# A change to a kernel

A Trainium2 kernel in Tile for eight cores. Each change is traced through the code before it is run; then its result is given, and at the end why.

## The inputs

From the reference program:

~~~python
kernel_name = 'mk_decoder_preln_d1_seqx_r8_fc74ea'
~~~

The reference program's inputs, by name, type and shape, before any split over the cores:

~~~text
x: bfloat16 [128, 64, 128]
ctx_1024: bfloat16 [128, 64, 128]
L0_attn_Wqkv: bfloat16 [128, 3072]
L0_attn_Wo: bfloat16 [1024, 128]
L0_attn_bo: bfloat16 [128]
L0_xattn_Wq: bfloat16 [128, 128]
L0_xattn_Wk: bfloat16 [128, 128]
L0_xattn_Wv: bfloat16 [128, 128]
L0_xattn_Wo: bfloat16 [128, 128]
L0_ffn_gate_w: bfloat16 [16, 128]
L0_ffn_gate_b: bfloat16 [16]
L0_ffn_We1: bfloat16 [16, 128, 64]
L0_ffn_be1: bfloat16 [16, 64]
L0_ffn_We2: bfloat16 [16, 64, 128]
L0_ffn_be2: bfloat16 [16, 128]
L0_ffn_We3: bfloat16 [16, 128, 64]
L0_ffn_be3: bfloat16 [16, 64]
L0_ffn_ws1: bfloat16 [128, 128]
L0_ffn_bs1: bfloat16 [128]
L0_ffn_ws2: bfloat16 [128, 128]
L0_ffn_bs2: bfloat16 [128]
L0_ffn_ws3: bfloat16 [128, 128]
L0_ffn_bs3: bfloat16 [128]
~~~

## The kernel

This version passes the check below.

~~~python
import math
import ml_dtypes
import numpy as np
from concourse import bass, mybir
from concourse.kernels.custom_comms.operand import get_peer_info
from concourse.libnrt import ArmIdentity
F32 = mybir.dt.float32
BF16 = mybir.dt.bfloat16
ACT = mybir.ActivationFunctionType
ALU = mybir.AluOpType
AX = mybir.AxisListType
NCORES = 8
NH = 2
HB = 8
HT = 512
NJ = 4
NEG = -1.0e9
SAFE = 311.0
def input_shard_spec():
    ax = ("core_a", "core_b", "hbm")
    return {"x": (ax, None, None), "ctx_1024": (ax, None, None)}
def _consts():
    bf = ml_dtypes.bfloat16
    p = np.arange(128)
    ident = np.eye(128, dtype=np.float32)
    pool = np.zeros((128, 16), np.float32)
    pool[p, (p // 64) * 8 + (p % 64) // 8] = 1.0 / 64.0
    hm = np.zeros((128, 4), np.float32)
    hm[p, (p // 8) % 4] = 1.0
    same = (p[:, None] // 8 == p[None, :] // 8).astype(np.float32)
    later = np.where(np.arange(64)[None, :] > (p % 64)[:, None], NEG, 0.0)
    seen = (np.arange(64)[None, :] >= (p % 64)[:, None]).astype(np.float32)
    ca = np.concatenate([ident, pool, hm, same, later, seen], axis=1).astype(bf)
    lm = np.zeros((128, 8, 2, 64), np.float32)
    for k in range(64):
        lm[k, :, :, k] = 1.0
    for h in range(16):
        lm[64 + h, h // 2, h % 2, :] = 1.0
    cm = np.zeros((128, 8, 64), np.float32)
    q = np.arange(64)
    cm[:64] = np.where(q[:, None] > q[None, :], NEG, 0.0)[:, None, :]
    cb = np.concatenate([lm.reshape(128, 1024)] + [cm.reshape(128, 512)] * NH, axis=1).astype(bf)
    ce = np.zeros((128, 8, 2, 64), np.float32)
    for e in range(16):
        ce[e, e // 2, e % 2, :] = 1.0
    return ca, cb, ce.reshape(128, 1024).astype(bf)
def kernel(tc, ins, outs):
    nc = tc.nc
    ins = {k: v[tuple(slice(None) for _ in v.shape)] for k, v in ins.items()}
    out = outs[0][:, :, :].flatten().rearrange("(r h j p d) -> r h p j d", r=NCORES, h=NH, j=NJ, p=128)
    ca_np, cb_np, ce_np = _consts()
    ca_d = nc.inline_tensor(ca_np, name="cst_a")
    cb_d = nc.inline_tensor(cb_np, name="cst_b")
    ce_d = nc.inline_tensor(ce_np, name="cst_e")
    from contextlib import ExitStack
    with ExitStack() as es:
        cp = es.enter_context(tc.tile_pool(name="const", bufs=1))
        wp = es.enter_context(tc.tile_pool(name="work", bufs=2))
        pw = es.enter_context(tc.tile_pool(name="pwarm", bufs=1, space=bass.MemoryType.PSUM))
        pp = es.enter_context(tc.tile_pool(name="psum", bufs=7, space=bass.MemoryType.PSUM))
        def ps(dtype=F32):
            return pp.tile([128, 512 if dtype == F32 else 1024], dtype, tag="ps", name="ps")
        def ct(shape, dtype, name):
            return cp.tile(shape, dtype, name=name)
        def wt(shape, dtype, name):
            return wp.tile(shape, dtype, name=name)
        xr = ins["x"].flatten().rearrange("(h j p d) -> h p j d", h=NH, j=NJ, p=128)
        cr = ins["ctx_1024"].flatten().rearrange("(h j p d) -> h p j d", h=NH, j=NJ, p=128)
        xin = [ct([128, NJ, 128], BF16, f"xin{h}") for h in range(NH)]
        cin = [ct([128, NJ, 128], BF16, f"cin{h}") for h in range(NH)]
        ca = ct([128, 404], BF16, "ca")
        cb = ct([128, 2048], BF16, "cb")
        wqkv = ct([128, 3072], BF16, "wqkv")
        ce = ct([128, 1024], BF16, "ce")
        wo = ct([128, 8, 128], BF16, "wo")
        xw = ct([128, 4, 128], BF16, "xw")
        we1 = ct([128, 16, 64], BF16, "we1")
        we3 = ct([128, 16, 64], BF16, "we3")
        we2 = ct([128, 8, 128], BF16, "we2")
        ws1 = ct([128, 128], BF16, "ws1")
        ws3 = ct([128, 128], BF16, "ws3")
        ws2 = ct([128, 128], BF16, "ws2")
        gw = ct([16, 128], BF16, "gw")
        gb = ct([128, 16], BF16, "gb")
        bo = ct([1, 128], BF16, "bo")
        b13 = ct([18, 128], BF16, "b13")
        b2a = ct([128, 128], BF16, "b2a")
        nc.sync.dma_start(xin[0][:], xr[0])
        nc.scalar.preload_act_table_set("natural_log_exp_and_others")
        nc.scalar.dma_start(ca[:], ca_d[:, :])
        nc.sync.dma_start(wqkv[:, 0:1024], ins["L0_attn_Wqkv"][:, 0:1024])
        nc.scalar.dma_start(wqkv[:, 1024:2048], ins["L0_attn_Wqkv"][:, 1024:2048])
        nc.sync.dma_start(xin[1][:], xr[1])
        nc.sync.dma_start(wqkv[:, 2048:3072], ins["L0_attn_Wqkv"][:, 2048:3072])
        nc.sync.dma_start(wo[:], ins["L0_attn_Wo"].rearrange("(h p) d -> p h d", p=128))
        nc.gpsimd.dma_start(bo[:], ins["L0_attn_bo"].rearrange("(o d) -> o d", o=1))
        nc.gpsimd.dma_start(xw[:, 1, :], ins["L0_xattn_Wk"][:, :])
        nc.gpsimd.dma_start(xw[:, 2, :], ins["L0_xattn_Wv"][:, :])
        nc.gpsimd.dma_start(xw[:, 0, :], ins["L0_xattn_Wq"][:, :])
        nc.gpsimd.dma_start(xw[:, 3, :], ins["L0_xattn_Wo"][:, :])
        nc.sync.dma_start(cin[0][:], cr[0])
        nc.sync.dma_start(cin[1][:], cr[1])
        nc.sync.dma_start(cb[:], cb_d[:, :])
        nc.sync.dma_start(we1[:], ins["L0_ffn_We1"].rearrange("e d i -> d e i"))
        nc.sync.dma_start(we3[:], ins["L0_ffn_We3"].rearrange("e d i -> d e i"))
        nc.sync.dma_start(we2[:], ins["L0_ffn_We2"].rearrange("(a b) i d -> (b i) a d", b=2))
        nc.sync.dma_start(ws1[:], ins["L0_ffn_ws1"][:, :])
        nc.sync.dma_start(ws3[:], ins["L0_ffn_ws3"][:, :])
        nc.sync.dma_start(ws2[:], ins["L0_ffn_ws2"][:, :])
        nc.sync.dma_start(gw[:], ins["L0_ffn_gate_w"][:, :])
        nc.sync.dma_start(gb[:], ins["L0_ffn_gate_b"].rearrange("(o d) -> o d", o=1).broadcast_to([128, 16]))
        nc.vector.memset(b2a[:], 0.0)
        nc.sync.dma_start(ce[:], ce_d[:, :])
        nc.sync.dma_start(b13[0:8, :], ins["L0_ffn_be1"].rearrange("(a b) i -> a (b i)", b=2))
        nc.sync.dma_start(b13[8:16, :], ins["L0_ffn_be3"].rearrange("(a b) i -> a (b i)", b=2))
        nc.sync.dma_start(b13[16:17, :], ins["L0_ffn_bs1"].rearrange("(o d) -> o d", o=1))
        nc.sync.dma_start(b13[17:18, :], ins["L0_ffn_bs3"].rearrange("(o d) -> o d", o=1))
        nc.sync.dma_start(b2a[0:16, :], ins["L0_ffn_be2"][:, :])
        nc.sync.dma_start(b2a[16:17, :], ins["L0_ffn_bs2"].rearrange("(o d) -> o d", o=1))
        ident = ca[:, 0:128]
        poolm = ca[:, 128:144]
        ones = ct([1, 128], BF16, "ones")
        nc.vector.memset(ones[:], 1.0)
        mhalf = ct([128, NJ], F32, "mhalf")
        nc.vector.memset(mhalf[:], -0.5)
        vaug = [ct([128, HB, 8, 18], BF16, f"vaug{h}") for h in range(NH)]
        vapad = [ct([128, 8, HB, 32], BF16, f"vapad{h}") for h in range(NH)]
        cta = [ct([128, HT], BF16, f"cta{h}") for h in range(NH)]
        for h in range(NH):
            nc.gpsimd.memset(vapad[h][:].bitcast(F32), 0.0)
            nc.gpsimd.memset(vaug[h][:].bitcast(F32), 0.0)
            nc.gpsimd.memset(vaug[h][0:64, :, :, 8:9], 1.0)
            nc.gpsimd.memset(vaug[h][64:128, :, :, 17:18], 1.0)
            nc.gpsimd.memset(cta[h][:].bitcast(F32), 0.0)
            nc.gpsimd.memset(cta[h][0:17, :], 1.0)
        wqT = ct([128, 8, 128], BF16, "wqT")
        wkT = ct([128, 8, 128], BF16, "wkT")
        xwT = ct([128, 4, 128], BF16, "xwT")
        gwT = ct([128, 16], BF16, "gwT")
        same = ca[:, 148:276]
        later = ca[:, 276:340]
        seen = ca[:, 340:404]
        gsum = ct([128, 1], F32, "gsum")
        kmax = ct([64, 1], F32, "kmax")
        bnd = ct([128, 2], BF16, "bnd")
        nc.vector.memset(bnd[:], 0.0)
        negm = ct([128, 80], BF16, "negm")
        nc.vector.memset(negm[:], 0.0)
        bmax = ct([1, 2], F32, "bmax")
        safe = ct([1, 1], mybir.dt.int32, "safe")
        b13T = ct([128, 18], F32, "b13T")
        def wprep_x():
            t = ps(BF16)
            for k in range(4):
                nc.tensor.transpose(t[:, k * 128:(k + 1) * 128], xw[:, k, :], ident)
            nc.scalar.copy(xwT[:], t[:, 0:512].rearrange("p (a b) -> p a b", a=4))
        def wprep_a():
            for dst, off in ((wqT, 0), (wkT, 1024)):
                t = ps(BF16)
                for k in range(8):
                    nc.tensor.transpose(t[:, k * 128:(k + 1) * 128], wqkv[:, off + k * 128: off + (k + 1) * 128], ident)
                nc.scalar.copy(dst[:], t[:].rearrange("p (a b) -> p a b", a=8))
        def wprep_f():
            t = ps(BF16)
            nc.tensor.transpose(t[:, 0:16], gw[:], ident[0:16, 0:16])
            nc.tensor.transpose(t[:, 32:50], b13[:], ident[0:18, 0:18])
            nc.vector.tensor_copy(gwT[:], t[:, 0:16])
            nc.vector.tensor_copy(b13T[:], t[:, 32:50])
        def layernorm(src, name, on_pool=False):
            st = wt([128, NJ, 6], F32, "st")
            mv = wt([128, NJ, 2], F32, "mv")
            for j in range(NJ):
                nc.vector.bn_stats(st[:, j, :], src[:, j, :])
            for j in range(NJ):
                nc.vector.bn_aggr(mv[:, j, :], st[:, j, :])
            rs = wt([128, NJ], F32, "rs")
            ve = wt([128, NJ], F32, "ve")
            nc.vector.tensor_scalar(ve[:], mv[:, :, 1], 1e-5, None, op0=ALU.add)
            if on_pool:
                nc.gpsimd.tensor_tensor(rs[:], ve[:], mhalf[:], op=ALU.pow)
            else:
                lv = wt([128, NJ], F32, "lv")
                nc.scalar.activation(lv[:], ve[:], ACT.Ln)
                nc.scalar.activation(rs[:], lv[:], ACT.Exp, scale=-0.5)
            xn = wt([128, NJ, 128], BF16, name)
            for j in range(NJ):
                nc.vector.tensor_scalar(xn[:, j, :], src[:, j, :], mv[:, j, 0:1], rs[:, j:j + 1],
                                        op0=ALU.subtract, op1=ALU.mult)
            return xn
        def transpose4(xn, name, engine):
            t = ps(BF16)
            for j in range(NJ):
                nc.tensor.transpose(t[:, j * 128:(j + 1) * 128], xn[:, j, :], ident)
            o = wt([128, HT], BF16, name)
            if engine == "act":
                nc.scalar.copy(o[:], t[:, 0:512])
            else:
                nc.vector.tensor_copy(o[:], t[:, 0:512])
            return o
        S = [dict() for _ in range(NH)]
        wbank = pw.tile([128, 512], F32, name="wbank")
        zero = ct([128, 512], BF16, "zero")
        nc.vector.memset(zero[:].bitcast(F32), 0.0)
        def warm(src=None, n=1):
            src = zero[:] if src is None else src
            if len(src.shape) > 2:
                names = "abcde"[:len(src.shape) - 1]
                src = src.rearrange("p " + " ".join(names) + " -> p (" + " ".join(names) + ")")
            for _ in range(n):
                nc.tensor.matmul(wbank[:], lhsT=zero[:, 0:128], rhs=src, start=True, stop=True)
        def ctx_prep(h):
            cT = transpose4(cin[h], "ctxT", "act")
            kt = ps()
            nc.tensor.matmul(kt[:], lhsT=xwT[:, 1, :], rhs=cT[:], start=True, stop=True)
            ks = wt([128, HT], BF16, "ks")
            nc.scalar.copy(ks[:], kt[:])
            sq = wt([128, HT], BF16, "ksq")
            nc.gpsimd.tensor_tensor(sq[:], ks[:], ks[:], op=ALU.mult)
            S[h]["sq"] = sq
            km = wt([128, HB, 4, 64], BF16, "km")
            for m in range(4):
                nc.vector.tensor_scalar(km[:, :, m, :], ks[:].rearrange("p (b t) -> p b t", b=HB),
                                        ca[:, 144 + m:145 + m], None, op0=ALU.mult)
            for half in range(2):
                vp = ps()
                for bb in range(4):
                    b = half * 4 + bb
                    for h2 in range(2):
                        nc.tensor.matmul(vp[h2 * 64:(h2 + 1) * 64, bb * 128:(bb + 1) * 128],
                                         lhsT=cT[:, b * 64:(b + 1) * 64], rhs=xwT[:, 2, :], start=True, stop=True)
                for h2 in range(2):
                    src = vp[h2 * 64:(h2 + 1) * 64, :].rearrange("p (b c t d) -> p (b c) t d", b=4, c=8, t=2)[:, :, h2, :]
                    dst = vaug[h][h2 * 64:(h2 + 1) * 64, half * 4:half * 4 + 4, :, h2 * 9:h2 * 9 + 8].rearrange(
                        "p b c d -> p (b c) d")
                    nc.scalar.copy(dst, src)
            S[h]["km"] = km
        flag = [None]
        def bound():
            bp = ps()
            nc.tensor.matmul(bp[:, 0:128], lhsT=xwT[:, 0, :], rhs=xwT[:, 0, :], start=True, stop=True)
            gm = wt([128, 128], F32, "gram")
            nc.vector.tensor_tensor(gm[:], bp[:, 0:128], same, op=ALU.mult)
            nc.vector.tensor_reduce(gsum[:], gm[:], axis=AX.X, op=ALU.add, apply_absolute_value=True)
            nc.gpsimd.tensor_copy(bnd[:, 0:1], gsum[:])
            yield
            kk = ps()
            for h in range(NH):
                nc.tensor.matmul(kk[32 * h:32 * h + 32, :], lhsT=same.rearrange("p (h d) -> p h d", d=4)[:, :, 0],
                                 rhs=S[h]["sq"][:], start=True, stop=True, tile_position=(0, 32 * h))
            nc.vector.tensor_reduce(kmax[:], kk[0:64, :], axis=AX.X, op=ALU.max)
            nc.gpsimd.tensor_copy(bnd[0:64, 1:2], kmax[:])
            yield
            t = ps(BF16)
            for c in range(2):
                nc.tensor.transpose(t[0:1, c * 128:(c + 1) * 128], bnd[:, c:c + 1], ident)
            nc.vector.tensor_reduce(bmax[:], t[0:1, 0:256].rearrange("p (c n) -> p c n", c=2), axis=AX.X, op=ALU.max)
            nc.vector.tensor_scalar(safe[:], bmax[:, 0:1], bmax[:, 1:2], SAFE, op0=ALU.mult, op1=ALU.is_le)
            flag[0] = nc.values_load(safe[:], engines=[mybir.EngineType.PE, mybir.EngineType.DVE], min_val=0, max_val=1)
        def row_max(h, qT, km):
            for j in range(NJ):
                mx = wt([128, 16], F32, "rmax")
                for g in range(4):
                    r = slice(32 * g, 32 * g + 32)
                    sc = ps()
                    for b2 in range(2):
                        b = 2 * j + b2
                        nc.tensor.matmul(sc[b2 * 64:(b2 + 1) * 64, 0:256], lhsT=qT[r, b * 64:(b + 1) * 64],
                                         rhs=km[r, b].rearrange("p m k -> p (m k)"), start=True, stop=True,
                                         tile_position=(32 * g, 64 * b2))
                    d = wt([128, 4, 64], F32, "rsc")
                    nc.vector.tensor_tensor(d[:], sc[:, 0:256].rearrange("p (m k) -> p m k", m=4),
                                            later.unsqueeze(1).broadcast_to([128, 4, 64]), op=ALU.add)
                    nc.vector.tensor_reduce(mx[:, 4 * g:4 * g + 4], d[:], axis=AX.X, op=ALU.max)
                nc.vector.tensor_scalar(negm[:, 64:80], mx[:], -1.0, None, op0=ALU.mult)
                t = ps(BF16)
                nc.tensor.transpose(t[0:80, 0:128], negm[:], ident)
                c = 1024 + h * 512 + j * 128
                nc.vector.tensor_copy(cb[64:80, c:c + 128], t[64:80, 0:128])
        def attn(h):
            xn = layernorm(xin[h], "xn")
            yield
            xT = transpose4(xn, "xnT", "act")
            pt = ps()
            for j in range(NJ):
                nc.tensor.matmul(pt[:, j * 16:(j + 1) * 16], lhsT=xn[:, j, :], rhs=poolm, start=True, stop=True)
            P = wt([128, 64], BF16, "P")
            nc.vector.tensor_copy(P[:], pt[:, 0:64])
            warm(xT[:])
            yield
            ap_ = ps()
            for k in range(8):
                nc.tensor.matmul(ap_[:, k * 64:(k + 1) * 64], lhsT=wqkv[:, k * 128:(k + 1) * 128], rhs=P[:],
                                 start=True, stop=True)
            ag = wt([128, 8, 64], BF16, "ag")
            nc.scalar.copy(ag[:], ap_[:].rearrange("p (a b) -> p a b", a=8))
            warm(xT[:])
            yield
            def proj(w, nm, engines):
                dst = wt([128, HB, 8, 2, 8], BF16, nm)
                banks = [ps(), ps()]
                for k in range(8):
                    for h2 in range(2):
                        nc.tensor.matmul(banks[h2][:, k * 64:(k + 1) * 64], lhsT=w[h2 * 64:(h2 + 1) * 64, k, :],
                                         rhs=ag[h2 * 64:(h2 + 1) * 64, k, :], start=True, stop=True)
                for h2 in range(2):
                    src = banks[h2][:].rearrange("p (k b i) -> p b k i", k=8, b=HB)
                    if engines[h2] == "act":
                        nc.scalar.copy(dst[:, :, :, h2, :], src)
                    else:
                        nc.vector.tensor_copy(dst[:, :, :, h2, :], src)
                return dst
            def shifted_exp(s, n, m, nm):
                mx = wt([128, n], F32, nm + "m")
                v = s[:].rearrange("p (n m) -> p n m", n=n)
                nc.vector.tensor_reduce(mx[:], v, axis=AX.X, op=ALU.max)
                d = wt([128, n, m], F32, nm + "d")
                nc.vector.tensor_tensor(d[:], v, mx[:].unsqueeze(2).broadcast_to([128, n, m]), op=ALU.subtract)
                e = wt([128, n, m], BF16, nm + "e")
                nc.scalar.activation(e[:], d[:], ACT.Exp)
                return e
            def inverse_sum(e, n, nm):
                sm = wt([128, n], F32, nm + "s")
                nc.vector.tensor_reduce(sm[:], e[:], axis=AX.X, op=ALU.add)
                rc = wt([128, n], F32, nm + "r")
                nc.vector.reciprocal(rc[:], sm[:])
                return rc
            def tr(src, nm):
                t = ps(BF16)
                for j in range(NJ):
                    nc.tensor.transpose(t[:, j * 128:(j + 1) * 128], src[:, j * 128:(j + 1) * 128], ident)
                o = wt([128, NJ, 128], BF16, nm)
                nc.scalar.copy(o[:].rearrange("p j c -> p (j c)"), t[:, 0:512])
                return o
            pa = proj(wkT, "pa", ("act", "dve"))
            yield
            s1 = ps()
            for b in range(HB):
                nc.tensor.matmul(s1[:, b * 64:(b + 1) * 64], lhsT=pa[:, b].rearrange("p k t i -> p (k t i)"),
                                 rhs=xT[:, b * 64:(b + 1) * 64], start=True, stop=True)
            warm(ag[:])
            e1 = shifted_exp(s1, 8, 64, "a")
            ra = proj(wqT, "ra", ("act", "dve"))
            yield
            s2 = ps()
            for b in range(HB):
                j, b2 = b // 2, b % 2
                nc.tensor.matmul(s2[b2 * 64:(b2 + 1) * 64, j * 128:(j + 1) * 128], lhsT=xT[:, b * 64:(b + 1) * 64],
                                 rhs=ra[:, b].rearrange("p k t i -> p (k t i)"), start=True, stop=True)
            warm(pa[:, 0:4], 2)
            yield
            p1T = tr(e1[:].rearrange("p n m -> p (n m)"), "p1T")
            e2 = shifted_exp(s2, 64, 8, "b")
            warm(ra[:, 0:4], 2)
            yield
            ub = [ps(), ps()]
            for j in range(NJ):
                for b2 in range(2):
                    r = slice(b2 * 64, (b2 + 1) * 64)
                    nc.tensor.matmul(ub[b2][:, j * 128:(j + 1) * 128], lhsT=xn[r, j, :], rhs=p1T[r, j, :],
                                     start=True, stop=True)
            r2 = inverse_sum(e2, 64, "b")
            p2 = wt([128, 64, 8], BF16, "p2")
            nc.gpsimd.tensor_tensor(p2[:], e2[:], r2[:].unsqueeze(2).broadcast_to([128, 64, 8]), op=ALU.mult)
            warm(e1[:], 1)
            uT = wt([128, 16, NJ, 2, 8], BF16, "uT")
            for b2 in range(2):
                src = ub[b2][:].rearrange("p (j h i) -> p h j i", j=NJ, h=16)
                if b2 == 0:
                    nc.scalar.copy(uT[:, :, :, b2, :], src)
                else:
                    nc.vector.tensor_copy(uT[:, :, :, b2, :], src)
            yield
            p2T = tr(p2[:].rearrange("p n m -> p (n m)"), "p2T")
            r1 = inverse_sum(e1, 8, "a")
            va = ps()
            for hh in range(16):
                k, h2 = hh // 2, hh % 2
                nc.tensor.matmul(va[h2 * 64:(h2 + 1) * 64, k * 64:(k + 1) * 64],
                                 lhsT=wqkv[:, 2048 + hh * 64:2048 + (hh + 1) * 64],
                                 rhs=uT[:, hh].rearrange("p j t i -> p (j t i)"), start=True, stop=True)
            for h2 in range(2):
                r = slice(h2 * 64, (h2 + 1) * 64)
                for u in range(2):
                    src = va[r, :].rearrange("p (g u b i) -> p g u b i", g=4, u=2, b=HB)[:, :, u]
                    dst = vapad[h][r].rearrange("p (g u) b c -> p g u b c", u=2)[:, :, u, :, u * 16 + h2 * 8:u * 16 + h2 * 8 + 8]
                    nc.scalar.copy(dst, src)
            yield
            warm(p1T[:], 2)
            ys = wt([128, HB, 128], BF16, "ys")
            for half in range(2):
                y = ps()
                for bb in range(4):
                    b = half * 4 + bb
                    for u in range(2):
                        for g in range(4):
                            nc.tensor.matmul(y[g * 32:(g + 1) * 32, bb * 128:(bb + 1) * 128],
                                             lhsT=vapad[h][:, 2 * g + u, b, :], rhs=wo[:, 2 * g + u, :],
                                             start=(u == 0), stop=(u == 1), tile_position=(0, 32 * g))
                nc.vector.tensor_tensor(ys[:, half * 4:half * 4 + 4, :], y[:].rearrange("p (b d) -> p b d", b=4),
                                        r1[:, half * 4:half * 4 + 4].unsqueeze(2).broadcast_to([128, 4, 128]), op=ALU.mult)
            yield
            warm(uT[:, 0:8], 1)
            ao = ps()
            nc.tensor.matmul(ao[:], lhsT=ones[:], rhs=bo[:].unsqueeze(1).broadcast_to([1, 4, 128]), start=True, stop=False,
                             skip_group_check=True)
            for b in range(HB):
                j, b2 = b // 2, b % 2
                nc.tensor.matmul(ao[b2 * 64:(b2 + 1) * 64, j * 128:(j + 1) * 128],
                                 lhsT=p2T[:, j, b2 * 64:(b2 + 1) * 64], rhs=ys[:, b, :], start=False, stop=True,
                                 skip_group_check=True)
            x1 = wt([128, NJ, 128], F32, "x1")
            nc.vector.tensor_tensor(x1[:], ao[:].rearrange("p (j d) -> p j d", j=NJ), xin[h][:], op=ALU.add)
            S[h]["x1"] = x1
        def xattn(h):
            x1, km = S[h]["x1"], S[h]["km"]
            xn = layernorm(x1, "xn")
            yield
            xT = transpose4(xn, "xnT", "act")
            yield
            qp = ps()
            nc.tensor.matmul(qp[:], lhsT=xwT[:, 0, :], rhs=xT[:], start=True, stop=True)
            qT = wt([128, HT], BF16, "qT")
            nc.scalar.copy(qT[:], qp[:])
            yield
            cmask = cb[:, 1024 + h * 512:1536 + h * 512]
            pts = []
            for quad in range(2):
                banks = [ps() for _ in range(4)]
                for bb in range(4):
                    b = quad * 4 + bb
                    for u in range(2):
                        for g in range(4):
                            r = slice(32 * g, 32 * g + 32)
                            nc.tensor.matmul(banks[g][:, u * 256 + bb * 64:u * 256 + (bb + 1) * 64],
                                             lhsT=km[r, b, 2 * u:2 * u + 2, :].rearrange("p t k -> p (t k)"),
                                             rhs=qT[r, b * 64:(b + 1) * 64],
                                             start=(bb == 0 and u == 0), stop=True, skip_group_check=True,
                                             tile_position=(32 * g, 0))
                with tc.If(flag[0] < 1):
                    if quad == 0:
                        row_max(h, qT, km)
                    for g in range(4):
                        for u in range(2):
                            nc.tensor.matmul(banks[g][:, u * 256:(u + 1) * 256],
                                             lhsT=cb[:, (2 * g + u) * 128:(2 * g + u + 1) * 128],
                                             rhs=cmask[:, quad * 256:(quad + 1) * 256],
                                             start=False, stop=True, skip_group_check=True)
                yield
                p = wp.tile([128, 4, 2, 4, 64], BF16, name="pt", bufs=4)
                for g in range(4):
                    nc.scalar.activation(p[:, g].rearrange("p u b q -> p (u b q)"), banks[g][:], ACT.Exp,
                                         scale=1.0 / math.sqrt(8.0))
                    v = p[:, g].rearrange("p u b q -> p (u b) q")
                    eng = nc.gpsimd if g == 0 else nc.vector
                    eng.tensor_tensor(v, v, seen.unsqueeze(1).broadcast_to([128, 8, 64]), op=ALU.mult)
                pts.append(p)
            yield
            conc = wt([128, NJ, 128], BF16, "conc")
            for quad in range(2):
                av = ps()
                for bb in range(4):
                    b = quad * 4 + bb
                    jj, b2 = bb // 2, bb % 2
                    for k in range(8):
                        g, u = k // 2, k % 2
                        nc.tensor.matmul(av[b2 * 64:(b2 + 1) * 64, jj * 144 + k * 18:jj * 144 + (k + 1) * 18],
                                         lhsT=pts[quad][:, g, u, bb, :], rhs=vaug[h][:, b, k, :], start=True, stop=True)
                v = av[:, 0:288].rearrange("p (n c) -> p n c", c=9)
                rc = wt([128, 32], F32, "rcx")
                nc.vector.reciprocal(rc[:], v[:, :, 8])
                nc.vector.tensor_tensor(conc[:, quad * 2:quad * 2 + 2, :].rearrange("p j (h d) -> p (j h) d", d=8),
                                        v[:, :, 0:8], rc[:].unsqueeze(2).broadcast_to([128, 32, 8]), op=ALU.mult)
            yield
            cT = transpose4(conc, "concT", "act")
            yield
            xo = ps()
            for j in range(NJ):
                nc.tensor.matmul(xo[:, j * 128:(j + 1) * 128], lhsT=cT[:, j * 128:(j + 1) * 128], rhs=xwT[:, 3, :],
                                 start=True, stop=True)
            x2 = wt([128, NJ, 128], F32, "x2")
            nc.vector.tensor_tensor(x2[:], xo[:].rearrange("p (j d) -> p j d", j=NJ), x1[:], op=ALU.add)
            S[h]["x2"] = x2
        gbe = ct([128, 16], F32, "gbe")
        eps_i = ct([128, 16], F32, "eps_i")
        def gate_const():
            for e in range(16):
                nc.gpsimd.memset(eps_i[:, e:e + 1], -e * 2.0 ** -26)
            nc.gpsimd.tensor_tensor(gbe[:], gb[:], eps_i[:], op=ALU.add)
        GJ = NH * NJ
        def gate(xTs):
            V = nc.vector
            gp = ps()
            for h in range(NH):
                while xTf[h] is None:
                    yield
                for j in range(NJ):
                    nc.tensor.matmul(gp[:, (h * NJ + j) * 16:(h * NJ + j + 1) * 16], lhsT=xTs[h][:, j * 128:(j + 1) * 128],
                                     rhs=gwT[:], start=True, stop=True)
            g3 = gp[:, 0:128].rearrange("p (j e) -> p j e", e=16)
            mx = wt([128, GJ], F32, "gmx")
            V.tensor_reduce(mx[:], g3, axis=AX.X, op=ALU.max)
            yield
            d = wt([128, GJ, 16], F32, "gd")
            V.tensor_tensor(d[:], g3, mx[:].unsqueeze(2).broadcast_to([128, GJ, 16]), op=ALU.subtract)
            th = wt([128, GJ, 16], F32, "gth")
            nc.scalar.activation(th[:], d[:], ACT.Tanh, scale=0.5)
            yield
            rd = wt([128, GJ, 16], F32, "grd")
            V.tensor_scalar(rd[:], th[:], -1.0, 1.0, op0=ALU.mult, op1=ALU.add)
            V.reciprocal(rd[:], rd[:])
            e = wt([128, GJ, 16], F32, "ge")
            V.scalar_tensor_tensor(e[:], th[:], 1.0, rd[:], op0=ALU.add, op1=ALU.mult)
            sm = wt([128, GJ], F32, "gs")
            V.tensor_reduce(sm[:], e[:], axis=AX.X, op=ALU.add)
            yield
            rc = wt([128, GJ], F32, "gr")
            V.reciprocal(rc[:], sm[:])
            orig = wt([128, GJ, 16], F32, "gorig")
            V.tensor_tensor(orig[:], e[:], rc[:].unsqueeze(2).broadcast_to([128, GJ, 16]), op=ALU.mult)
            sc = wt([128, GJ, 16], F32, "gsc")
            V.tensor_tensor(sc[:], orig[:], gbe[:].unsqueeze(1).broadcast_to([128, GJ, 16]), op=ALU.add)
            yield
            v4 = sc[:].rearrange("p j (g c d) -> p (j g) c d", c=2, d=2)
            hi = wt([128, GJ * 4, 2], F32, "ghi")
            lo = wt([128, GJ * 4, 2], F32, "glo")
            V.tensor_tensor(hi[:], v4[:, :, :, 0], v4[:, :, :, 1], op=ALU.max)
            V.tensor_tensor(lo[:], v4[:, :, :, 0], v4[:, :, :, 1], op=ALU.min)
            t1 = wt([128, GJ * 4], F32, "gt1")
            t2 = wt([128, GJ * 4], F32, "gt2")
            t3 = wt([128, GJ * 4], F32, "gt3")
            V.tensor_tensor(t1[:], hi[:, :, 0], hi[:, :, 1], op=ALU.max)
            V.tensor_tensor(t2[:], hi[:, :, 0], hi[:, :, 1], op=ALU.min)
            V.tensor_tensor(t3[:], lo[:, :, 0], lo[:, :, 1], op=ALU.max)
            V.tensor_tensor(t2[:], t2[:], t3[:], op=ALU.max)
            gs = wt([128, GJ, 4], F32, "ggs")
            V.tensor_tensor(gs[:].rearrange("p j g -> p (j g)"), t1[:], t2[:], op=ALU.add)
            yield
            def second(v, nm):
                q4 = v.rearrange("p j (c d) -> p j c d", d=2)
                h_ = wt([128, GJ, 2], F32, nm + "h")
                l_ = wt([128, GJ, 2], F32, nm + "l")
                V.tensor_tensor(h_[:], q4[:, :, :, 0], q4[:, :, :, 1], op=ALU.max)
                V.tensor_tensor(l_[:], q4[:, :, :, 0], q4[:, :, :, 1], op=ALU.min)
                u1 = wt([128, GJ], F32, nm + "u")
                u2 = wt([128, GJ], F32, nm + "v")
                V.tensor_tensor(u1[:], h_[:, :, 0], h_[:, :, 1], op=ALU.min)
                V.tensor_tensor(u2[:], l_[:, :, 0], l_[:, :, 1], op=ALU.max)
                V.tensor_tensor(u1[:], u1[:], u2[:], op=ALU.max)
                return u1
            kth = second(gs[:], "gk")
            keep = wt([128, GJ, 4], F32, "gkeep")
            V.tensor_tensor(keep[:], gs[:], kth[:].unsqueeze(2).broadcast_to([128, GJ, 4]), op=ALU.is_ge)
            pen = wt([128, GJ * 4], F32, "gpen")
            V.tensor_scalar(pen[:], keep[:].rearrange("p j g -> p (j g)"), 1.0, 1.0e9, op0=ALU.subtract, op1=ALU.mult)
            yield
            ms = wt([128, GJ, 16], F32, "gms")
            V.tensor_tensor(ms[:].rearrange("p j (g c) -> p (j g) c", g=4), sc[:].rearrange("p j (g c) -> p (j g) c", g=4),
                            pen[:].unsqueeze(2).broadcast_to([128, GJ * 4, 4]), op=ALU.add)
            f1_ = wt([128, GJ, 4], F32, "gf1")
            f2_ = wt([128, GJ, 4], F32, "gf2")
            V.tensor_tensor(f1_[:].rearrange("p j g -> p (j g)"), t1[:], pen[:], op=ALU.add)
            V.tensor_tensor(f2_[:].rearrange("p j g -> p (j g)"), t2[:], pen[:], op=ALU.add)
            yield
            m2 = second(f1_[:], "gq")
            w2_ = wt([128, GJ, 2], F32, "gw2")
            V.tensor_tensor(w2_[:], f2_[:, :, 0:2], f2_[:, :, 2:4], op=ALU.max)
            w1_ = wt([128, GJ], F32, "gw1")
            V.tensor_tensor(w1_[:], w2_[:, :, 0], w2_[:, :, 1], op=ALU.max)
            V.tensor_tensor(m2[:], m2[:], w1_[:], op=ALU.max)
            yield
            sel = wt([128, GJ, 16], F32, "gsel")
            V.tensor_tensor(sel[:], ms[:], m2[:].unsqueeze(2).broadcast_to([128, GJ, 16]), op=ALU.is_ge)
            V.tensor_tensor(cmb[:], orig[:], sel[:], op=ALU.mult)
            yield
        cmb = ct([128, NH * NJ, 16], BF16, "gcmb")
        cd = nc.dram_tensor("comb1", [16, HT], BF16)
        csb = ct([128, 8, HT], BF16, "csb1")
        def gate_t():
            for h in (1, 0):
                t = ps(BF16)
                for j in range(NJ):
                    nc.tensor.transpose(t[0:16, j * 128:(j + 1) * 128], cmb[:, h * NJ + j, :], ident)
                if h:
                    nc.vector.tensor_copy(cta[h][0:16, :], t[0:16, 0:512])
                    nc.sync.dma_start(cd[:, :], cta[h][0:16, :])
                    for e2 in range(2):
                        src = cd[:, :].rearrange("(k e) t -> e k t", e=2)[e2].unsqueeze(0).broadcast_to([64, 8, HT])
                        nc.sync.dma_start(csb[e2 * 64:(e2 + 1) * 64, :, :], src)
                else:
                    nc.scalar.copy(cta[h][0:16, :], t[0:16, 0:512])
            yield
        xTf = [None, None]
        hh0 = [[None] * 9 for _ in range(NH)]
        def f0(h):
            xn = layernorm(S[h]["x2"], "xn3", on_pool=h > 0)
            yield
            xTf[h] = transpose4(xn, "xT3", "act")
            yield
        def f1(h):
            xT = xTf[h]
            for k in [8] + list(range(8)):
                w1 = we1[:, 2 * k:2 * k + 2, :].rearrange("p a b -> p (a b)") if k < 8 else ws1[:]
                w3 = we3[:, 2 * k:2 * k + 2, :].rearrange("p a b -> p (a b)") if k < 8 else ws3[:]
                c1 = k if k < 8 else 16
                c3 = 8 + k if k < 8 else 17
                h1 = ps()
                nc.tensor.matmul(h1[:], lhsT=w1, rhs=xT[:], start=True, stop=True)
                h3 = ps()
                nc.tensor.matmul(h3[:], lhsT=w3, rhs=xT[:], start=True, stop=True)
                s = wp.tile([128, HT], BF16, name="silu", bufs=4)
                nc.scalar.activation(s[:], h1[:], ACT.Silu, bias=b13T[:, c1:c1 + 1])
                hh = cp.tile([128, HT], BF16, name=f"hh{h}_{k}")
                if k in (0, 2, 4):
                    z = wp.tile([128, HT], BF16, name="z3", bufs=3)
                    nc.scalar.activation(z[:], h3[:], ACT.Identity, bias=b13T[:, c3:c3 + 1])
                    nc.gpsimd.tensor_tensor(hh[:], z[:], s[:], op=ALU.mult)
                else:
                    nc.vector.scalar_tensor_tensor(hh[:], h3[:], b13T[:, c3:c3 + 1], s[:], op0=ALU.add, op1=ALU.mult)
                hh0[h][k] = hh
                yield
        def f2(h):
            ct_ = cta[h]
            y = ps()
            for j in range(NJ):
                nc.tensor.matmul(y[:, j * 128:(j + 1) * 128], lhsT=ct_[:, j * 128:(j + 1) * 128], rhs=b2a[:],
                                 start=(j == 0), stop=False, skip_group_check=True)
            for j in range(NJ):
                nc.tensor.matmul(y[:, j * 128:(j + 1) * 128], lhsT=hh0[h][8][:, j * 128:(j + 1) * 128], rhs=ws2[:],
                                 start=False, stop=False, skip_group_check=True)
            yield
            for k in range(8):
                hh = wp.tile([128, HT], BF16, name="hhc", bufs=4)
                if h:
                    eng = nc.gpsimd if k % 4 == 3 else nc.vector
                    eng.tensor_tensor(hh[:], hh0[h][k][:], csb[:, k, :], op=ALU.mult)
                else:
                    cx = ps()
                    nc.tensor.matmul(cx[:], lhsT=ce[:, k * 128:(k + 1) * 128], rhs=ct_[:], start=True, stop=True)
                    if k % 4 == 0:
                        cs = wp.tile([128, HT], BF16, name="cs", bufs=2)
                        nc.scalar.copy(cs[:], cx[:])
                        nc.gpsimd.tensor_tensor(hh[:], hh0[h][k][:], cs[:], op=ALU.mult)
                    else:
                        nc.vector.tensor_tensor(hh[:], hh0[h][k][:], cx[:], op=ALU.mult)
                for j in range(NJ):
                    nc.tensor.matmul(y[:, j * 128:(j + 1) * 128], lhsT=hh[:, j * 128:(j + 1) * 128], rhs=we2[:, k, :],
                                     start=False, stop=(k == 7), skip_group_check=True)
                yield
            nc.vector.tensor_tensor(xo_[h][:], y[:].rearrange("p (j d) -> p j d", j=NJ), S[h]["x2"][:], op=ALU.add)
        xo_ = [ct([128, NJ, 128], BF16, f"xo{h}") for h in range(NH)]
        got = [nc.dram_tensor(f"got{h}", [NCORES - 1, HT, 128], BF16) for h in range(NH)]
        out_c = outs[0][:, :, :].flatten().rearrange("(r h p f) -> h p r f", r=NCORES, h=NH, p=128)
        def run(*gens):
            live = list(gens)
            n = 0
            while live:
                for e in list(live):
                    if e[0] > n and len(live) > 1:
                        continue
                    if next(e[1], live) is live:
                        live.remove(e)
                n += 1
        def twice(g):
            for _ in g:
                next(g, None)
                yield
        def pre():
            wprep_x()
            yield
            for h in range(NH):
                ctx_prep(h)
                yield
            yield from bound()
            yield
            wprep_f()
            gate_const()
            yield
        groups = [list(range(NCORES))]
        by_rank = {a.logical: a for a in (ArmIdentity(k, n=128) for k in range(128))}
        warm(n=8)
        wprep_a()
        run((0, attn(0)), (2, attn(1)), (6, pre()))
        run((0, xattn(0)), (2, xattn(1)))
        with tc.manual_schedule(engines={mybir.EngineType.PE}):
            f00 = f0(0)
            for _ in f00:
                pass
            run((0, twice(gate(xTf))), (0, f0(1)), (0, f1(0)), (4, f1(1)), (11, gate_t()))
        def send(cc, h):
            nc.scalar.dma_start(out[0, h], xo_[h][:])
            for arm in tc.SwitchCoreId([mybir.EngineType.Pool, mybir.EngineType.SP], n=128):
                r = arm.logical % 8
                chip = [by_rank[arm.logical - r + k] for k in range(NCORES)]
                if r:
                    peer = get_peer_info(arm.pa, chip[0].pa)
                    cc.remote_dma(got[h][r - 1].rearrange("(j p) d -> p j d", p=128), xo_[h][:], remote_sem=cc.sems[h],
                                  pid=peer.peer_pid, routing_id=peer.peer_routing_id, dma_engine_mask=peer.peer_dma_mask)
                else:
                    total = sum(bin(get_peer_info(c.pa, arm.pa).peer_dma_mask).count("1") for c in chip[1:])
                    cc.wait_entry_barrier(synchronizes=[])
                    cc.wait_inc(cc.sems[h], total, acquire=[got[h][:]])
                    nc.sync.dma_start(out_c[h][:, 1:], got[h][:, :, :].flatten().rearrange("(r p f) -> p r f", p=128, f=512))
        with tc.collective(replica_groups=groups, shared_outs=[g[:] for g in got], sems=2) as cc:
            def tail(h):
                yield from f2(h)
                send(cc, h)
            run((0, tail(0)), (7, tail(1)))
~~~

## The check

Each version is built for the chip and then run in the instruction-level simulator with its race detector on. The run must end, and the outputs must be finite and agree with the reference within bounds. A version can fail by a data race, a semaphore race, a deadlock, NaN or inf, wrong values, a read of memory that it has not written, or a refusal by the build. The simulator fills memory that was never written with NaN and refuses most reads of bytes that still belong to an earlier tile. Tile gives a tile its slot at its first write; tiles of one tag take their slots in the order in which the code first writes them, while other ready work may be reordered; a deadlock over slots is found when the kernel is built.

## Change 1, to the kernel above

~~~diff
--- before.py
+++ after.py
@@ -30,7 +30,7 @@
     same = (p[:, None] // 8 == p[None, :] // 8).astype(np.float32)
     later = np.where(np.arange(64)[None, :] > (p % 64)[:, None], NEG, 0.0)
     seen = (np.arange(64)[None, :] >= (p % 64)[:, None]).astype(np.float32)
-    ca = np.concatenate([ident, pool, hm, same, later, seen], axis=1).astype(bf)
+    ca = np.concatenate([ident, pool, hm, same, later, seen, -ident, np.ones((128, 1), np.float32)], axis=1).astype(bf)
     lm = np.zeros((128, 8, 2, 64), np.float32)
     for k in range(64):
         lm[k, :, :, k] = 1.0
@@ -68,7 +68,7 @@
         cr = ins["ctx_1024"].flatten().rearrange("(h j p d) -> h p j d", h=NH, j=NJ, p=128)
         xin = [ct([128, NJ, 128], BF16, f"xin{h}") for h in range(NH)]
         cin = [ct([128, NJ, 128], BF16, f"cin{h}") for h in range(NH)]
-        ca = ct([128, 404], BF16, "ca")
+        ca = ct([128, 533], BF16, "ca")
         cb = ct([128, 2048], BF16, "cb")
         wqkv = ct([128, 3072], BF16, "wqkv")
         ce = ct([128, 1024], BF16, "ce")
@@ -140,8 +140,10 @@
         same = ca[:, 148:276]
         later = ca[:, 276:340]
         seen = ca[:, 340:404]
+        minus = ca[:, 404:532]
+        one = ca[:, 532:533]
         gsum = ct([128, 1], F32, "gsum")
-        kmax = ct([64, 1], F32, "kmax")
+        kmax = ct([128, 1], F32, "kmax")
         bnd = ct([128, 2], BF16, "bnd")
         nc.vector.memset(bnd[:], 0.0)
         negm = ct([128, 80], BF16, "negm")
@@ -219,7 +221,7 @@
             S[h]["sq"] = sq
             km = wt([128, HB, 4, 64], BF16, "km")
             for m in range(4):
-                nc.vector.tensor_scalar(km[:, :, m, :], ks[:].rearrange("p (b t) -> p b t", b=HB),
+                nc.gpsimd.tensor_scalar(km[:, :, m, :], ks[:].rearrange("p (b t) -> p b t", b=HB),
                                         ca[:, 144 + m:145 + m], None, op0=ALU.mult)
             for half in range(2):
                 vp = ps()
@@ -245,10 +247,12 @@
             yield
             kk = ps()
             for h in range(NH):
-                nc.tensor.matmul(kk[32 * h:32 * h + 32, :], lhsT=same.rearrange("p (h d) -> p h d", d=4)[:, :, 0],
-                                 rhs=S[h]["sq"][:], start=True, stop=True, tile_position=(0, 32 * h))
-            nc.vector.tensor_reduce(kmax[:], kk[0:64, :], axis=AX.X, op=ALU.max)
-            nc.gpsimd.tensor_copy(bnd[0:64, 1:2], kmax[:])
+                for j in range(NJ):
+                    c = (h * NJ + j) * 16
+                    nc.tensor.matmul(kk[:, c:c + 16], lhsT=S[h]["sq"][:, j * 128:(j + 1) * 128],
+                                     rhs=same.rearrange("p (h d) -> p h d", d=8)[:, :, 0], start=True, stop=True)
+            nc.vector.tensor_reduce(kmax[:], kk[:, 0:128], axis=AX.X, op=ALU.max)
+            nc.gpsimd.tensor_copy(bnd[:, 1:2], kmax[:])
             yield
             t = ps(BF16)
             for c in range(2):
@@ -310,13 +314,13 @@
                         nc.vector.tensor_copy(dst[:, :, :, h2, :], src)
                 return dst
             def shifted_exp(s, n, m, nm):
-                mx = wt([128, n], F32, nm + "m")
+                mx = wt([128, n], BF16, nm + "m")
                 v = s[:].rearrange("p (n m) -> p n m", n=n)
                 nc.vector.tensor_reduce(mx[:], v, axis=AX.X, op=ALU.max)
-                d = wt([128, n, m], F32, nm + "d")
-                nc.vector.tensor_tensor(d[:], v, mx[:].unsqueeze(2).broadcast_to([128, n, m]), op=ALU.subtract)
+                nc.tensor.matmul(s[:], lhsT=minus, rhs=mx[:].unsqueeze(2).broadcast_to([128, n, m]),
+                                 start=False, stop=True, skip_group_check=True)
                 e = wt([128, n, m], BF16, nm + "e")
-                nc.scalar.activation(e[:], d[:], ACT.Exp)
+                nc.scalar.activation(e[:], v, ACT.Exp)
                 return e
             def inverse_sum(e, n, nm):
                 sm = wt([128, n], F32, nm + "s")
@@ -336,7 +340,7 @@
             s1 = ps()
             for b in range(HB):
                 nc.tensor.matmul(s1[:, b * 64:(b + 1) * 64], lhsT=pa[:, b].rearrange("p k t i -> p (k t i)"),
-                                 rhs=xT[:, b * 64:(b + 1) * 64], start=True, stop=True)
+                                 rhs=xT[:, b * 64:(b + 1) * 64], start=(b == 0), stop=False, skip_group_check=True)
             warm(ag[:])
             e1 = shifted_exp(s1, 8, 64, "a")
             ra = proj(wqT, "ra", ("act", "dve"))
@@ -345,7 +349,8 @@
             for b in range(HB):
                 j, b2 = b // 2, b % 2
                 nc.tensor.matmul(s2[b2 * 64:(b2 + 1) * 64, j * 128:(j + 1) * 128], lhsT=xT[:, b * 64:(b + 1) * 64],
-                                 rhs=ra[:, b].rearrange("p k t i -> p (k t i)"), start=True, stop=True)
+                                 rhs=ra[:, b].rearrange("p k t i -> p (k t i)"), start=(j == 0), stop=False,
+                                 skip_group_check=True)
             warm(pa[:, 0:4], 2)
             yield
             p1T = tr(e1[:].rearrange("p n m -> p (n m)"), "p1T")
@@ -358,6 +363,13 @@
                     r = slice(b2 * 64, (b2 + 1) * 64)
                     nc.tensor.matmul(ub[b2][:, j * 128:(j + 1) * 128], lhsT=xn[r, j, :], rhs=p1T[r, j, :],
                                      start=True, stop=True)
+            sp = ps()
+            for b in range(HB):
+                j, b2 = b // 2, b % 2
+                r = slice(b2 * 64, (b2 + 1) * 64)
+                nc.tensor.matmul(sp[:, b:b + 1], lhsT=p1T[r, j, :], rhs=one[r, :], start=True, stop=True)
+            r1 = wt([128, HB], F32, "ar")
+            nc.vector.reciprocal(r1[:], sp[:, 0:HB])
             r2 = inverse_sum(e2, 64, "b")
             p2 = wt([128, 64, 8], BF16, "p2")
             nc.gpsimd.tensor_tensor(p2[:], e2[:], r2[:].unsqueeze(2).broadcast_to([128, 64, 8]), op=ALU.mult)
@@ -371,7 +383,6 @@
                     nc.vector.tensor_copy(uT[:, :, :, b2, :], src)
             yield
             p2T = tr(p2[:].rearrange("p n m -> p (n m)"), "p2T")
-            r1 = inverse_sum(e1, 8, "a")
             va = ps()
             for hh in range(16):
                 k, h2 = hh // 2, hh % 2
~~~

### Trace

1. The hunks in order.
   - `_consts`: `ca` gains `-ident` (128 columns) and a column of ones.
   - The `ca` tile grows from 404 to 533 columns.
   - `minus` and `one` are new views, and `kmax` becomes [128, 1].
   - `km` moves from `nc.vector` to `nc.gpsimd`.
   - `bound`: `kk` becomes eight matmuls of 16 columns; the reduce reads `kk[:, 0:128]` and `bnd[:, 1:2]` is copied whole.
   - `shifted_exp`: `mx` becomes BF16, the subtraction becomes an accumulating matmul into `s`, and Exp reads PSUM.
   - `s1` and `s2`: the start and stop flags change.
   - A new `sp` tile (tag `ps`) takes eight one-column matmuls; `r1` is its reciprocal, under tag `ar`.
   - The old `inverse_sum(e1, 8, "a")` goes.

2. Width of `ca`: 128 + 16 + 4 + 128 + 64 + 64 = 404, then 128 gives 532 and 1 gives 533. `minus = ca[:, 404:532]` and `one = ca[:, 532:533]` match the concatenation. Both are written by the one `nc.scalar.dma_start(ca[:], ca_d[:, :])`, which Tile orders before any reader. Growth is 258 bytes per partition, while the F32 `d` tiles (2 KiB each, two tags, two slots) go away. Space closes.

3. `km` on GpSimd: `ks`, `ca[:, 144+m:145+m]` and `km` all lie in SBUF, so no PSUM operand reaches that engine. The [128, 1] scalar is bf16, at its own dtype. The Trainium skill states own-dtype reads for the Vector engine and does not say the same of a GpSimd pointer scalar. The printed lines show no refusal; a small doubt stays.

4. `bound`: does `kk` hold every key norm? For h=0, j=0, c=0 and `kk[:, 0:16]` is written; for h=0, j=3, c=48; for h=1, j=3, c=112 and the last column is 127. `same` viewed with d=8 at index 0 gives 16 columns, one per head. `lhsT` is `sq[:, j*128:(j+1)*128]`, K=128 and M=128, so every partition of `kk[:, 0:128]` is written before the reduce. Each start=True clears bits and not data, and nothing accumulates afterwards. `kmax` [128, 1] fits, and the reduce after the transpose of `bnd[:, 1:2]` takes the maximum over 128 partitions. The bound equals the old one.

5. `s1`: K=128 and M=128, so every output covers all partitions. b=0 has start=True, clears the whole bank and sets columns 0:64. b=1 writes 64:128 where bits are clear, so it overwrites; b=7 writes 448:512 likewise. When `minus` comes with start=False, all 512 columns are set and it adds -mx. The rhs broadcast [128, 8, 64] has 512 elements against `s[:]`. Arithmetic closes.

6. `s2`: does the second start destroy the first? b=0 writes partitions 0:64 with start=True, b=1 writes 64:128 with start=True. By the Trainium skill's PSUM page the zero region is bank times written quadrants, so b=1 clears quadrants 2 and 3 only. b=2 (j=1, partitions 0:64, columns 128:256) overwrites clear bits, and b=7 fills 384:512 of the upper half. `minus` then adds everywhere. Both b2 groups use K=128 with different column tiles, which may share a bank.

7. Does a BF16 maximum change the result? The same rounded shift enters every term of a row, and `r1` and `r2` normalise by sums of the same exponentials, so it cancels. The exponent can exceed zero only by the rounding of the maximum. A max reduce accumulates nothing; the printed lines do not show whether the builder objects to its bf16 output. Order is reduce, matmul, Exp on one tile, so Tile supplies the waits.

8. Slots: `ps` has 7. In the segment that writes `ub`, two `ub` banks and `sp` are live, while the other attention stream may hold one `s2` across a yield. That is four. The reads of `ub` and `sp` depend on no later `ps` tile, and `s2` of the other stream is not needed by these. No cycle follows.

9. Values of `sp`: `p1T[b2*64+t, j, c]` is `e1[c, 2j+b2, t]`. With lhsT `p1T[r, j, :]` [64, 128] and rhs `one[r, :]` [64, 1], `sp[:, b]` is the sum over 64 tokens for b. `r1` is [128, 8], read later as `r1[:, half*4:half*4+4]`. Shape and meaning match, and `p1T` is written a segment earlier.

10. Which part of the array runs these matmuls? b=0: b2=0, r = 0:64, so row tile 0, output `sp[:, 0:1]`. b=1: b2=1, r = 64:128, so row tile 64, output `sp[:, 1:2]`. b=2 goes back to row tile 0, column 2; b=7 is row tile 64, column 7. M=128, so every one writes all four quadrants. All eight columns lie in one 2 KiB bank.

11. Is anything between b=0 and b=1 on TensorE? The loop issues one matmul after another with no other engine between, so no semaphore wait separates them. The Trainium skill's PSUM page states that different row tiles may not access one bank at the same time and that software must keep them apart; the page reports a collision error, or silently wrong sums at 1 to 2 columns. Its TensorE page states that matmuls in distinct row groups run concurrently, starting about 4 ns apart. Queue order does not separate these writes. Does Tile? Its tracker gives two TensorE instructions queue order only, which is enough except across row tiles, and asks for a PSUM tile per row tile.

12. Do neighbours keep the rule? The `ub` loop just above has the same row split and writes `ub[b2]`, a bank per row tile. `proj` uses `banks[h2]` for the same split, and xattn uses `banks[g]`. `sp` alone mixes both row tiles in one bank.

13. The remaining hunk: removal of `inverse_sum(e1, 8, "a")` drops tag `as`, and its result `r1` is now made earlier under `ar`, before its reader. No explicit wait went with it.

14. Weighing: steps 2 and 4 to 9 close on arithmetic and order; steps 3 and 7 leave small doubts about a build refusal. Step 11 holds on every schedule, since b=0 and b=1 are adjacent on TensorE with nothing to order their writes to one bank. The forecast is a PSUM bank conflict between row tiles on `sp`, reported as a data race.

Verdict before the run: it fails with a data race (chance of passing: 14 in 100).

### Result

The version failed with a data race.

~~~text
concourse.bass_interp.WorkerRaceCondition: Worker process crashed during simulation: 1 (exit code 1), 2 (exit code 1), 3 (exit code 1), 4 (exit code 1), 5 (exit code 1), 6 (exit code 1), 7 (exit code 1), 8 (exit code 1)
Worker 1 raised bass_rust.PsumBankConflict: PSUM bank conflict (core 0): PE WRITE(ps_482) and the earlier PE WRITE(ps_482) both use PSUM bank 3, partitions 0-31, and nothing orders them: the earlier instruction is PE instruction #348 and engine PE is only synchronized with PE instructions through #288. PSUM collision: two Tensor Engine matmuls from different row tiles (stationary operands at SBUF partitions 0 and 64, tiling mode 64x128) write the same PSUM bank quadrant (partitions 0-127 and 0-127) without ordering. The PE array runs different row tiles of one tiling mode concurrently; on trn2 [cut]
Prior Instruction I-483 :  PE Matmult wait:S[Activation_88]>=16 out=[dt.float32@ps_482_set:[[512, 128], [1, 1]]] in=[dt.bfloat16@ca_110_set+532:[[533, 64], [1, 1]], dt.bfloat16@p1T_421_set:[[512, 64], [1, 128]]] start_tensor_calc=True stop_tensor_calc=True tile_size=(64, 128) tile_position=(0, 0) ldweights=False  layer=timed_kernel
Current Instruction I-484 :  PE Matmult out=[dt.float32@ps_482_set+1:[[512, 128], [1, 1]]] in=[dt.bfloat16@ca_110_set+34644:[[533, 64], [1, 1]], dt.bfloat16@p1T_421_set+32768:[[512, 64], [1, 128]]] start_tensor_calc=True stop_tensor_calc=True tile_size=(64, 128) tile_position=(64, 0) ldweights=False  layer=timed_kernel
Prior Instruction Traceback:
File "kernel.py", line 693, in kernel
run((0, attn(0)), (2, attn(1)), (6, pre()))
File "kernel.py", line 671, in run
if next(e[1], live) is live:
File "kernel.py", line 370, in attn
nc.tensor.matmul(sp[:, b:b + 1], lhsT=p1T[r, j, :], rhs=one[r, :], start=True, stop=True)
~~~

## Trying a fix

Steps 10 and 11 found this: I-483 (row tile 0, column 0) and I-484 (row tile 64, column 1) write `ps_482`, bank 3, and I-484 carries no wait. The repair drops the row split: a two-column half mask makes each j one 128-row matmul, costing no extra slot.

~~~diff
--- before.py
+++ after.py
@@ -31,5 +31,6 @@
     later = np.where(np.arange(64)[None, :] > (p % 64)[:, None], NEG, 0.0)
     seen = (np.arange(64)[None, :] >= (p % 64)[:, None]).astype(np.float32)
-    ca = np.concatenate([ident, pool, hm, same, later, seen, -ident, np.ones((128, 1), np.float32)], axis=1).astype(bf)
+    halves = (p[:, None] // 64 == np.arange(2)[None, :]).astype(np.float32)
+    ca = np.concatenate([ident, pool, hm, same, later, seen, -ident, halves], axis=1).astype(bf)
     lm = np.zeros((128, 8, 2, 64), np.float32)
     for k in range(64):
@@ -69,5 +70,5 @@
         xin = [ct([128, NJ, 128], BF16, f"xin{h}") for h in range(NH)]
         cin = [ct([128, NJ, 128], BF16, f"cin{h}") for h in range(NH)]
-        ca = ct([128, 533], BF16, "ca")
+        ca = ct([128, 534], BF16, "ca")
         cb = ct([128, 2048], BF16, "cb")
         wqkv = ct([128, 3072], BF16, "wqkv")
@@ -142,5 +143,5 @@
         seen = ca[:, 340:404]
         minus = ca[:, 404:532]
-        one = ca[:, 532:533]
+        halves = ca[:, 532:534]
         gsum = ct([128, 1], F32, "gsum")
         kmax = ct([128, 1], F32, "kmax")
@@ -365,8 +366,6 @@
                                      start=True, stop=True)
             sp = ps()
-            for b in range(HB):
-                j, b2 = b // 2, b % 2
-                r = slice(b2 * 64, (b2 + 1) * 64)
-                nc.tensor.matmul(sp[:, b:b + 1], lhsT=p1T[r, j, :], rhs=one[r, :], start=True, stop=True)
+            for j in range(NJ):
+                nc.tensor.matmul(sp[:, 2 * j:2 * j + 2], lhsT=p1T[:, j, :], rhs=halves, start=True, stop=True)
             r1 = wt([128, HB], F32, "ar")
             nc.vector.reciprocal(r1[:], sp[:, 0:HB])
~~~

Partition b2*64+t of `p1T[:, j, :]` meets a 1 only in mask column b2, so columns 2j and 2j+1 hold the sums for b = 2j and 2j+1. All four matmuls use 128 rows, leaving one row tile on the bank. `ca` reaches 534 columns and the slot count stays. The masked products add zeros to finite values. What remains is a later fault hidden by the early stop, such as in the accumulating subtraction; the traced flags make that unlikely. Chance of passing: 87 in 100.

The patched version passed the check.

The pass confirms that the collision on `sp` is gone and that no fault hid behind it in this run; the patched version was not run on a chip. The patch cures the fault: no second row tile is left on that bank. It keeps all that the change set out to do and gives up one more `ca` column and multiplications by zero. The printed code shows no other place to mend.

## Why change 1 failed

The deciding rule stands in both the message and the Trainium skill's PSUM page: different row tiles of one tiling mode may not write the same PSUM bank and 32-partition quadrant at the same time, and software must order them. Disjoint columns do not help. Before the change `r1` came from `inverse_sum(e1, 8, "a")`, a Vector reduction in SBUF, so no matmul took part in it.

A run on the chip would be at risk too: the skill reports silently wrong sums at 1-2 fp32 columns per matmul for two such writes, and each write here is one column.

The trace in hindsight. The forecast was right, and by the real cause: steps 10, 11 and 12 hold and decide the case. Step 8 miscounted, though its answer stands: `run` starts `attn(1)` two rounds after `attn(0)`, so in code order neither stream has an `s2` waiting when the other writes `ub` and `sp`, and three slots are live there, not four. It also left the third stream, `pre()`, uncounted; that stream reads each of its `ps` tiles before it yields. The doubts of steps 3 and 7, a bf16 pointer scalar on GpSimd and the bf16 maximum, are settled as no build refusal: the failing version was built and simulated, and the patched version keeps both lines and passes.

To carry over. When a change adds TensorE matmuls whose contraction rows lie in different row tiles, check that no two row tiles write the same PSUM bank and 32-partition quadrant with nothing to order them, even if the output columns are disjoint.
